# A change to a kernel

A Trainium2 kernel in Tile for eight cores. Each change is traced through the code before it is run; then its result is given, and at the end why.

## The inputs

From the reference program:

~~~python
kernel_name = 'mk_macaron_d2_jaxref_r4_62ea2a'
~~~

The reference program's inputs, by name, type and shape, before any split over the cores:

~~~text
L0_attn_x: bfloat16 [2, 2048, 256]
L0_attn_Wq: bfloat16 [256, 256]
L0_attn_Wk: bfloat16 [256, 256]
L0_attn_Wv: bfloat16 [256, 256]
L0_attn_Wo: bfloat16 [256, 256]
L0_ffn_gate_w: bfloat16 [2, 256]
L0_ffn_w1: bfloat16 [2, 256, 1024]
L0_ffn_b1: bfloat16 [2, 1024]
L0_ffn_w2: bfloat16 [2, 1024, 256]
L0_ffn_b2: bfloat16 [2, 256]
L0_ffn_sw1: bfloat16 [256, 1024]
L0_ffn_sb1: bfloat16 [1024]
L0_ffn_sw2: bfloat16 [1024, 256]
L0_ffn_sb2: bfloat16 [256]
L1_attn_W_qkv: bfloat16 [256, 256]
L1_attn_W_o: bfloat16 [256, 256]
L1_ffn_w_gate: bfloat16 [704, 256]
L1_ffn_w_up: bfloat16 [704, 256]
L1_ffn_w_down: bfloat16 [256, 704]
~~~

## The kernel

This version passes the check below. Parts that the changes do not touch are left out, as marked.

~~~python
import concourse.bass as bass
from concourse import mybir
F32 = mybir.dt.float32
BF = mybir.dt.bfloat16
U16 = mybir.dt.uint16
I32 = mybir.dt.int32
ENGS = (mybir.EngineType.PE, mybir.EngineType.Activation, mybir.EngineType.DVE)
SAFE_NORM2 = 440.0
SHIFT = 40.0
A = mybir.AluOpType
AF = mybir.ActivationFunctionType
AX = mybir.AxisListType
PSUM = bass.MemoryType.PSUM
RG = [list(range(8))]
ALL8 = ("core_a", "core_b", "hbm")
def input_shard_spec():
    return {
        "L0_attn_x": (None, ALL8, None),
        "L1_ffn_w_gate": (ALL8, None),
        "L1_ffn_w_up": (ALL8, None),
        "L1_ffn_w_down": (ALL8, None),
    }
class K:
    def __init__(self, tc, ins, outs):
        self.tc, self.nc, self.ins, self.out = tc, tc.nc, ins, outs[0]
        self.flip = 0
        self.flag = [None, None]
    def evac(self, out, in_):
        self.flip ^= 1
        if self.flip:
            self.nc.vector.tensor_copy(out, in_)
        else:
            self.nc.scalar.copy(out, in_)
    def bcast(self, dst, src, pattern, rearrange=False):
        with self.tc.collective(replica_groups=RG, shared_outs=[dst], sems=1) as cc:
            (recv,) = cc.sems
            kw = {"rearrange": pattern} if rearrange else {"repeat": pattern}
            inc = cc.remote_dma_broadcast_einops(dst, src, remote_sem=recv, **kw)
            cc.wait_inc(recv, inc, acquire=[dst])
    def setup(self):
        nc, ins, cp = self.nc, self.ins, self.cp
        v, g = nc.vector, nc.gpsimd
        self.x = []
        for b in range(2):
            xb = cp.tile([128, 2, 256], BF, name=f"xin{b}")
            nc.sync.dma_start(out=xb[:], in_=ins["L0_attn_x"][b].rearrange("(t p) f -> p t f", p=128))
            self.x.append(xb)
        gw = cp.tile([128, 2, 256], BF, name="gw")
        nc.scalar.dma_start(out=gw[:], in_=ins["L0_ffn_gate_w"][:, :].unsqueeze(0).to_broadcast([128, 2, 256]))
        bl = cp.tile([24, 128], BF, name="bl")
        nc.scalar.dma_start(out=bl[0:8, :], in_=ins["L0_ffn_sb1"][:].rearrange("(c p) -> c p", p=128))
        nc.scalar.dma_start(out=bl[8:24, :], in_=ins["L0_ffn_b1"][:, :].rearrange("e (c p) -> (e c) p", p=128))
        self.w1 = cp.tile([128, 3, 2, 1024], BF, name="w1")
        self.w2 = cp.tile([128, 24, 256], BF, name="w2")
# ... lines 55 to 60 left out
        b2 = cp.tile([128, 3, 256], BF, name="b2")
# ... lines 62 to 64 left out
        for k, n in enumerate(("L0_attn_Wk", "L0_attn_Wv", "L0_attn_Wq", "L0_attn_Wo", "L1_attn_W_qkv", "L1_attn_W_o")):
            if k == 0:
                wt = self.wk.tile([128, 6, 512], BF, name="wt", tag="big", bufs=2)
# ... lines 68 to 70 left out
        wgu = cp.tile([88, 2, 256], BF, name="wgu")
        nc.sync.dma_start(out=wgu[:, 0], in_=ins["L1_ffn_w_gate"][:, :])
        nc.sync.dma_start(out=wgu[:, 1], in_=ins["L1_ffn_w_up"][:, :])
        wdn = cp.tile([32, 704], BF, name="wdn")
        nc.sync.dma_start(out=wdn[:], in_=ins["L1_ffn_w_down"][:, :])
        self.wgu_l, self.wdn_l = wgu, wdn
        idn = cp.tile([128, 128], BF, name="idn")
        g.memset(idn[:], 0.0)
        g.affine_select(idn[:], idn[:], pattern=[[-1, 128]], compare_op=A.not_equal, fill=1.0, base=0, channel_multiplier=1)
        self.idn = idn
        ex = cp.tile([128, 3], F32, name="ex")
        g.memset(ex[:], -0.5)
        g.memset(ex[:, 2:3], -SHIFT)
        self.ex = ex
        gd = cp.tile([128, 256], F32, name="gd")
        v.tensor_tensor(gd[:], gw[:, 1], gw[:, 0], A.subtract)
        self.gd = gd
        pb = self.psum("mB", BF)
        nc.tensor.transpose(pb[:, 0:24], bl[:], idn[0:24, 0:24])
        self.b1 = cp.tile([128, 24], F32, name="b1")
        v.tensor_copy(self.b1[:], pb[:, 0:24])
        hb = cp.tile([128, 256], F32, name="hb")
        g.tensor_tensor(hb[:], b2[:, 0], b2[:, 1], A.add)
        g.tensor_tensor(hb[:], hb[:], b2[:, 2], A.add)
        g.tensor_scalar(hb[:], hb[:], 0.5, None, A.mult)
        self.hb = hb
    def setup2(self):
        nc, cp = self.nc, self.cp
        v, g = nc.vector, nc.gpsimd
        cm = cp.tile([128, 128], BF, name="cm")
# ... lines 101 to 103 left out
        sm = cp.tile([128, 16, 17], BF, name="sm")
# ... lines 105 to 111 left out
        pm = cp.tile([128, 2], F32, name="pm")
        pmt = cp.tile([128, 8], F32, name="pmt")
# ... lines 114 to 119 left out
        tab = cp.tile([128, 8, 8], BF, name="tab")
# ... lines 121 to 124 left out
        w8 = cp.tile([128, 8], F32, name="w8")
        v.tensor_copy(w8[:], tab[:].rearrange("p a b -> p (a b)")[:, bass.ds(pid * 8, 8)])
        wi = cp.tile([128, 8, 128], BF, name="wi")
# ... lines 128 to 131 left out
        self.wkv = cp.tile([128, 2, 512], BF, name="wkv")
        self.wq = cp.tile([128, 2, 256], BF, name="wq")
        self.wo = cp.tile([128, 2, 256], BF, name="wo")
        self.wqkv1 = cp.tile([128, 2, 256], BF, name="wqkv1")
        self.wo1 = cp.tile([128, 2, 256], BF, name="wo1")
        dst = {
            "L0_attn_Wk": self.wkv[:, :, 0:256], "L0_attn_Wv": self.wkv[:, :, 256:512], "L0_attn_Wq": self.wq[:],
            "L0_attn_Wo": self.wo[:], "L1_attn_W_qkv": self.wqkv1[:], "L1_attn_W_o": self.wo1[:],
        }
# ... lines 141 to 148 left out
        wk = self.wk
        gq = wk.tile([88, 512], BF, name="gq", tag="ET", bufs=3)
        yield from self.quant(self.wgu_l[:].rearrange("p a b -> p (a b)"), gq[:], 88, 512)
        dq = wk.tile([32, 704], BF, name="dq", tag="ET", bufs=3)
        yield from self.quant(self.wdn_l[:], dq[:], 32, 704)
        gt = cp.tile([128, 4, 88], BF, name="gt")
# ... lines 155 to 158 left out
        dt = cp.tile([128, 6, 32], BF, name="dt")
        nc.gpsimd.memset(dt[:, 5], 0.0)
        p = self.psum("mB", BF)
        for k in range(6):
            n = 128 if k < 5 else 64
            nc.tensor.transpose(p[0:n, k * 32:k * 32 + 32], dq[:, k * 128:k * 128 + n], self.idn[0:32, 0:32])
        nc.vector.tensor_copy(dt[:, 0:5], p[:, 0:160].rearrange("p (a b) -> p a b", b=32))
        nc.vector.tensor_copy(dt[0:64, 5], p[0:64, 160:192])
        self.gT = cp.tile([128, 8, 4, 88], BF, name="gT")
        self.dT = cp.tile([128, 8, 6, 32], BF, name="dT")
        self.bcast(self.gT[:], gt[:], "R p a b -> S p R a b")
        self.bcast(self.dT[:], dt[:], "R p a b -> S p R a b")
        yield
    def psum(self, tag, dt=F32):
        bufs = {"mA": 3, "mB": 2, "tA": 2, "acc": 1}[tag]
        n = 512 if dt == F32 else 1024
        return self.ps.tile([128, n], dt, name="ps_" + tag, tag=tag, bufs=bufs)
    def quant(self, h, out, np_, n):
        nc, wk = self.nc, self.wk
        v = nc.vector
        nb = n // 16
        C = 1.5 * 2.0 ** 22
        blk = lambda ap: ap.rearrange("p (n k) -> p n k", k=16)
        am = wk.tile([128, nb], F32, name="q_am", bufs=2)[0:np_]
        v.tensor_reduce(am, blk(h), AX.X, A.max, apply_absolute_value=True)
        s = wk.tile([128, nb], F32, name="q_s", bufs=2)[0:np_]
        v.tensor_scalar(s, am, 1.0 / 6.0, 1e-12, A.mult, A.max)
        rs = wk.tile([128, nb], F32, name="q_rs", bufs=2)[0:np_]
        v.reciprocal(rs, s)
        ns = wk.tile([128, nb], F32, name="q_ns", bufs=2)[0:np_]
        v.tensor_scalar(ns, s, -1.0, None, A.mult)
        z = wk.tile([128, n], F32, name="q_z", bufs=2)[0:np_]
        v.tensor_tensor(blk(z), blk(h), rs.unsqueeze(2).to_broadcast([np_, nb, 16]), A.mult)
        y = wk.tile([128, n], BF, name="q_y", bufs=2)[0:np_]
        nc.scalar.mul(y, z, 2.0 ** 22)
        yield
        yi = y.bitcast(U16)
        v.tensor_scalar(yi, yi, 0x7F80, 0x0040, A.bitwise_and, A.bitwise_or)
        u = wk.tile([128, n], F32, name="q_u", bufs=2)[0:np_]
        v.scalar_tensor_tensor(u, y, C, z, A.max, A.add)
        d = wk.tile([128, n], BF, name="q_d", bufs=2)[0:np_]
        v.scalar_tensor_tensor(d, y, C, u, A.max, A.subtract)
        nc.gpsimd.tensor_tensor(blk(out), blk(d), ns.unsqueeze(2).to_broadcast([np_, nb, 16]), A.mult)
        yield
    def ln_stats(self, x):
        nc, wk = self.nc, self.wk
        st = wk.tile([128, 2, 6], F32, name="ln_st", bufs=2)
        mv = wk.tile([128, 2, 2], F32, name="ln_mv", bufs=4)
        ve = wk.tile([128, 2], F32, name="ln_ve", bufs=2)
        rs = wk.tile([128, 2], F32, name="ln_rs", bufs=4)
        for t in range(2):
            nc.vector.bn_stats(st[:, t], x[:, t])
            nc.vector.bn_aggr(mv[:, t], st[:, t])
        nc.vector.tensor_scalar(ve[:], mv[:, :, 1], 1e-5, None, A.add)
        nc.gpsimd.tensor_tensor(rs[:], ve[:], self.ex[:, 0:2], A.pow)
        return mv, rs
    def transpose2(self, dst, src, tag, eng="v"):
        nc = self.nc
        p = self.psum(tag, BF)
        for kc in range(2):
            for t in range(2):
                nc.tensor.transpose(p[:, kc * 256 + t * 128:kc * 256 + t * 128 + 128],
                                    src[:, t, kc * 128:kc * 128 + 128], self.idn[:])
        pv = p[:, 0:512].rearrange("p (a b) -> p a b", a=2)
        if eng == "v":
            nc.vector.tensor_copy(dst, pv)
        else:
            nc.scalar.copy(dst, pv)
    def ffn0(self, b):
        nc, wk = self.nc, self.wk
        v = nc.vector
        x = self.x[b]
        mv, rs = self.ln_stats(x)
        gs = wk.tile([128, 2], F32, name="gs", bufs=2)
        junk = wk.tile([128, 256], F32, name="junk", bufs=1)
        xT = wk.tile([128, 3, 2, 256], BF, name="xT", bufs=2)
        sc = wk.tile([128, 3, 2], F32, name="sc", bufs=2)
        def variant(e, r):
            xn = wk.tile([128, 2, 256], BF, name="xn", bufs=3)
            for t in range(2):
                v.tensor_scalar(xn[:, t], x[:, t], mv[:, t, 0:1], r[:, t:t + 1], A.subtract, A.mult)
            self.transpose2(xT[:, e], xn, "tA", "s" if e == 1 else "v")
        variant(0, rs)
        yield
        for t in range(2):
            v.scalar_tensor_tensor(junk[:], x[:, t], mv[:, t, 0:1], self.gd[:], A.subtract, A.mult, accum_out=gs[:, t:t + 1])
        v.scalar_tensor_tensor(sc[:, 2], gs[:], 0.0, rs[:], A.is_gt, A.mult)
        v.tensor_tensor(sc[:, 1], rs[:], sc[:, 2], A.subtract)
        variant(1, sc[:, 1])
        yield
        variant(2, sc[:, 2])
        yield
        xb = wk.tile([128, 2, 256], F32, name="xb", tag="xo", bufs=6)
        for t in range(2):
            nc.gpsimd.tensor_tensor(xb[:, t], x[:, t], self.hb[:], A.add)
        hT = wk.tile([128, 24, 256], BF, name="hT", tag="big", bufs=2)
        for e in range(3):
            for q in range(4):
                m = self.psum("mA")
                for j in range(2):
                    hc = q * 2 + j
                    for kc in range(2):
                        nc.tensor.matmul(m[:, j * 256:j * 256 + 256], self.w1[:, e, kc, hc * 128:hc * 128 + 128], xT[:, e, kc],
                                         start=kc == 0, stop=kc == 1)
                for j in range(2):
                    c = e * 8 + q * 2 + j
                    if j:
                        v.tensor_scalar(hT[:, c], m[:, 256:512], self.b1[:, c:c + 1], 0.0, A.add, A.max)
                    else:
                        nc.scalar.activation(hT[:, c], m[:, 0:256], AF.Relu, bias=self.b1[:, c:c + 1])
                yield
        xo = wk.tile([128, 2, 256], F32, name="xo", tag="xo", bufs=6)
        for t in range(2):
            a = self.psum("mA" if t else "acc")
            for c in range(24):
                nc.tensor.matmul(a[:, 0:256], hT[:, c, t * 128:t * 128 + 128], self.w2[:, c], start=c == 0, stop=c == 23)
                if c % 8 == 7:
                    yield
            v.scalar_tensor_tensor(xo[:, t], a[:, 0:256], 0.5, xb[:, t], A.mult, A.add)
        self.x[b] = xo
    def attn0(self, b):
        nc, wk = self.nc, self.wk
        v, s = nc.vector, nc.scalar
        x = self.x[b]
        mv, rs = self.ln_stats(x)
        xn = wk.tile([128, 2, 256], BF, name="xn", bufs=3)
        for t in range(2):
            v.tensor_scalar(xn[:, t], x[:, t], mv[:, t, 0:1], rs[:, t:t + 1], A.subtract, A.mult)
        xT = wk.tile([128, 2, 256], BF, name="xTa", bufs=2)
        self.transpose2(xT[:], xn, "mB", "s")
        yield
        ktok = wk.tile([128, 2, 256], BF, name="ktok", bufs=2)
        va = self.va[b]
        for t in range(2):
# ... lines 293 to 295 left out
            mn = wk.tile([128, 256], F32, name="mn1", bufs=2)
# ... lines 297 to 301 left out
        st = self.psum("mB")
        sb = wk.tile([128, 2, 272], BF, name="sb", bufs=2)
# ... lines 304 to 309 left out
        sg = wk.tile([128, 8, 272], BF, name="sg", tag="net", bufs=2)
        self.bcast(sg[:], sb[:, 1], "R p f -> S p R f")
        yield
        kT = wk.tile([128, 2, 256], BF, name="kT", bufs=2)
# ... lines 314 to 319 left out
        mn = wk.tile([128, 512], F32, name="mn", tag="mnx", bufs=2)
# ... lines 321 to 323 left out
        qT = wk.tile([128, 2, 256], BF, name="qT", bufs=2)
        v.scalar_tensor_tensor(qT[:].rearrange("p a b -> p (a b)"), m[:], 0.0, mn[:], A.max, A.add)
        qm = wk.tile([128, 2, 2, 256], BF, name="qm", bufs=2)
# ... lines 327 to 329 left out
        Am = wk.tile([128, 2, 4, 4, 128], BF, name="Am", tag="big", bufs=2)
# ... lines 331 to 347 left out
        pb = wk.tile([128, 272], BF, name="pb", bufs=2)
        s.copy(pb[:], pp[:, 0:272])
        yield
        xo = wk.tile([128, 2, 256], F32, name="xo", tag="xo", bufs=6)
        for t in range(2):
# ... lines 353 to 364 left out
            den = wk.tile([128, 16], F32, name="den", bufs=2)
            v.tensor_scalar(den[:], ov[:, :, 16], 1e-6, None, A.max)
            v.reciprocal(den[:], den[:])
            on = wk.tile([128, 256], BF, name="on", bufs=2)
# ... lines 369 to 372 left out
            yield
        self.x[b] = xo
    def proj_add(self, on, w, xin, xout, tag):
        nc, wk = self.nc, self.wk
        p = self.psum(tag, BF)
        for fc in range(2):
            nc.tensor.transpose(p[:, fc * 128:fc * 128 + 128], on[:, fc * 128:fc * 128 + 128], self.idn[:])
        oT = wk.tile([128, 256], BF, name="oT", bufs=2)
        nc.scalar.copy(oT[:], p[:, 0:256])
        m = self.psum(tag)
        for fc in range(2):
            nc.tensor.matmul(m[:, 0:256], oT[:, fc * 128:fc * 128 + 128], w[:, fc], start=fc == 0, stop=fc == 1)
        nc.vector.tensor_tensor(xout, m[:, 0:256], xin, A.add)
    def ffn1_tile(self, b, t, x, xT, xo, tg, last):
        nc, wk = self.nc, self.wk
        v, s = nc.vector, nc.scalar
        h = wk.tile([128, 704], F32, name="h", bufs=2)
        for ih in range(2):
            ms = [self.psum(tg), self.psum(tg)]
            for gu in range(2):
                for kc in range(2):
                    nc.tensor.matmul(ms[gu][:, 0:352].rearrange("p (r n) -> p r n", r=4), xT[:, kc, t * 128:t * 128 + 128],
                                     self.gT[:, ih * 4:ih * 4 + 4, gu * 2 + kc], start=kc == 0, stop=kc == 1)
            th = wk.tile([128, 352], F32, name="th", bufs=2)
            s.activation(th[:], ms[0][:, 0:352], AF.Tanh, scale=0.5)
            v.scalar_tensor_tensor(th[:], th[:], 1.0, ms[0][:, 0:352], A.add, A.mult)
            v.scalar_tensor_tensor(h[:, ih * 352:ih * 352 + 352], th[:], 0.5, ms[1][:, 0:352], A.mult, A.mult)
            yield
        hq = wk.tile([128, 704], BF, name="hq", bufs=2)
        yield from self.quant(h[:], hq[:], 128, 704)
        p = self.psum(tg, BF)
        for k in range(6):
            n = 128 if k < 5 else 64
            nc.tensor.transpose(p[0:n, k * 128:k * 128 + 128], hq[:, k * 128:k * 128 + n], self.idn[:])
        hqT = wk.tile([128, 6, 128], BF, name="hqT", bufs=2)
        s.copy(hqT[:, 0:5], p[:, 0:640].rearrange("p (a b) -> p a b", b=128))
        v.tensor_copy(hqT[0:64, 5], p[0:64, 640:768])
        yield
        m = self.psum(tg)
        for k in range(6):
            n = 128 if k < 5 else 64
            nc.tensor.matmul(m[:, 0:256].rearrange("p (r n) -> p r n", r=8), hqT[0:n, k], self.dT[0:n, :, k],
                             start=k == 0, stop=k == 5)
        v.scalar_tensor_tensor(xo[:, t], m[:, 0:256], 0.5, x[:, t], A.mult, A.add)
        if last:
            fin = wk.tile([128, 8, 256], BF, name="fin", tag="net", bufs=2)
            self.bcast(fin[:], xo[:, t], "R p f -> S p R f")
            nc.sync.dma_start(out=self.out[b].rearrange("(r t p) f -> p t r f", t=2, p=128)[:, t], in_=fin[:])
        yield
    def ffn1(self, b, last=False, tags=("mB", "mB")):
        nc, wk = self.nc, self.wk
        v, s = nc.vector, nc.scalar
        x = self.x[b]
        mv, rs = self.ln_stats(x)
        xo = wk.tile([128, 2, 256], BF if last else F32, name="xob" if last else "xo", tag="xob" if last else "xo",
                     bufs=2 if last else 6)
        xq = wk.tile([128, 2, 256], BF, name="xq", bufs=2)
        xf = wk.tile([128, 2, 256], F32, name="xf", tag="mnx", bufs=2)
        for t in range(2):
            v.tensor_scalar(xf[:, t], x[:, t], mv[:, t, 0:1], rs[:, t:t + 1], A.subtract, A.mult)
        yield
        yield from self.quant(xf[:].rearrange("p t f -> p (t f)"), xq[:].rearrange("p t f -> p (t f)"), 128, 512)
        xT = wk.tile([128, 2, 256], BF, name="xTa", bufs=2)
        self.transpose2(xT[:], xq, tags[0], "s")
        yield
        g0 = self.ffn1_tile(b, 0, x, xT, xo, tags[0], last)
        g1 = self.ffn1_tile(b, 1, x, xT, xo, tags[1], last)
        for st in range(9):
            if st < 6:
                next(g0)
            if st >= 2 + 0 and st - 2 < 6:
                next(g1)
            yield
        for g_ in (g0, g1):
            for _ in g_:
                pass
        self.x[b] = xo
    def attn1_in(self, b, tg="mB"):
        nc, wk = self.nc, self.wk
        v, s = nc.vector, nc.scalar
        x = self.x[b]
        mv, rs = self.ln_stats(x)
        xn = wk.tile([128, 2, 256], BF, name="xn", bufs=3)
        for t in range(2):
            v.tensor_scalar(xn[:, t], x[:, t], mv[:, t, 0:1], rs[:, t:t + 1], A.subtract, A.mult)
        xT = wk.tile([128, 2, 256], BF, name="xTa", bufs=2)
        self.transpose2(xT[:], xn, tg, "s")
        yield
        m = self.psum(tg)
        qs = wk.tile([128, 2, 256], BF, name="qs", bufs=2)
        for t in range(2):
            for kc in range(2):
                nc.tensor.matmul(m[:, t * 256:t * 256 + 256], xT[:, kc, t * 128:t * 128 + 128], self.wqkv1[:, kc],
                                 start=kc == 0, stop=kc == 1)
        s.copy(qs[:].rearrange("p a b -> p (a b)"), m[:])
        qr = wk.tile([128, 16, 32], BF, name="qr", bufs=2)
        self.bcast(qr[:].rearrange("p (r t) f -> p r t f", t=2), qs[:], "R p t (S f) -> S p R t f", rearrange=True)
        yield
        xp = self.xp[b]
        v.tensor_copy(xp[:].rearrange("p i (h d) -> p i h d", h=2)[:, :, :, 0:16], qr[:].rearrange("p i (h d) -> p i h d", h=2))
        for c in range(2):
            p = self.psum(tg, BF)
            for i in range(8):
                nc.tensor.transpose(p[0:64, i * 128:i * 128 + 128], xp[:, c * 8 + i], self.idn[:])
            v.tensor_copy(self.XT[b][0][0:16, c * 1024:c * 1024 + 1024], p[0:16, :])
            s.copy(self.XT[b][1][32:48, c * 1024:c * 1024 + 1024], p[32:48, :])
        self.guard(b, tg)
        yield
    def guard(self, b, tg):
        nc, wk = self.nc, self.wk
        v = nc.vector
        xh = self.xp[b][:].rearrange("p i (h d) -> p i h d", h=2)[:, :, :, 0:16]
        sq = wk.tile([128, 512], F32, name="sq", tag="mnx", bufs=2)
        sv = sq[:].rearrange("p (i h d) -> p i h d", i=16, h=2)
        v.tensor_tensor(sv, xh, xh, A.mult)
        n2 = wk.tile([128, 32], F32, name="n2", tag="junk", bufs=1)
        v.tensor_reduce(n2[:], sq[:].rearrange("p (a d) -> p a d", d=16), AX.X, A.add)
        mx = wk.tile([128, 1], BF, name="mx", tag="n1", bufs=2)
        v.tensor_reduce(mx[:], n2[:], AX.X, A.max)
        p = self.psum(tg, BF)
        nc.tensor.transpose(p[0:1, 0:128], mx[:], self.idn[:])
        m1 = wk.tile([1, 1], F32, name="m1", tag="n1", bufs=2)
        v.tensor_reduce(m1[:], p[0:1, 0:128], AX.X, A.max)
        fl = self.cp.tile([1, 1], I32, name=f"fl{b}")
        v.tensor_scalar(fl[:], m1[:], SAFE_NORM2, None, A.is_gt)
        self.flag[b] = nc.values_load(fl[0:1, 0:1], engines=ENGS, min_val=0, max_val=1)
    def attn1_safe(self, b, ao):
        nc, wk = self.nc, self.wk
        v, s = nc.vector, nc.scalar
        xp = self.xp[b]
        for h in range(2):
            XT = self.XT[b][h]
            for i in range(16):
                mx = wk.tile([128, 4], F32, name="smx", tag="den", bufs=2)
                q = XT[:, i * 128:i * 128 + 128]
                for c in range(4):
                    m = self.psum("mA")
                    nc.tensor.matmul(m[:], q, XT[:, c * 512:c * 512 + 512], start=True, stop=True)
                    v.tensor_reduce(mx[:, c:c + 1], m[:], AX.X, A.max)
                nm = wk.tile([128, 1], F32, name="snm", tag="n1", bufs=2)
                v.tensor_reduce(nm[:], mx[:], AX.X, A.max)
                v.tensor_scalar(nm[:], nm[:], -0.25, None, A.mult)
                a = self.psum("acc")
                for c in range(4):
                    m = self.psum("mA")
                    nc.tensor.matmul(m[:], q, XT[:, c * 512:c * 512 + 512], start=True, stop=True)
                    E = wk.tile([128, 512], BF, name="Eu", bufs=4)
                    s.activation(E[:], m[:], AF.Exp, scale=0.25, bias=nm[:])
                    p = self.psum("tA", BF)
                    for k in range(4):
                        nc.tensor.transpose(p[:, k * 128:k * 128 + 128], E[:, k * 128:k * 128 + 128], self.idn[:])
                    T = wk.tile([128, 512], BF, name="ETu", bufs=3)
                    v.tensor_copy(T[:], p[:, 0:512])
                    for k in range(4):
                        j = c * 4 + k
                        nc.tensor.matmul(a[:, 0:17], T[:, k * 128:k * 128 + 128], xp[:, j, h * 32:h * 32 + 17],
                                         start=j == 0, stop=j == 15)
                den = wk.tile([128, 1], F32, name="sden", tag="n1", bufs=2)
                v.reciprocal(den[:], a[:, 16:17])
                v.tensor_scalar(ao[:, i, h * 16:h * 16 + 16], a[:, 0:16], den[:], None, A.mult)
    def attn1(self, b):
        nc, wk = self.nc, self.wk
        v, s = nc.vector, nc.scalar
        xp = self.xp[b]
        blocks = [(i, j) for i in range(16) for j in range(i, 16)]
        groups = [blocks[k:k + 4] for k in range(0, 136, 4)]
        G = len(groups)
        units = [(h, k) for h in range(2) for k in range(G)]
        ao = wk.tile([128, 16, 32], BF, name="ao", bufs=2)
        V = lambda i, h: xp[:, i, h * 32:h * 32 + 17]
        acc = {}
        def pv(lhsT, h, src, dst):
            first = h not in acc
            if first:
                acc[h] = self.psum("acc")
            nc.tensor.matmul(acc[h][:, dst * 17:dst * 17 + 17], lhsT, V(src, h), start=first, stop=True,
                             skip_group_check=True)
        def scores(h, gr):
            XT = self.XT[b][h]
            m = self.psum("mA")
            k = 0
            while k < 4:
                i, j = gr[k]
                n = 1
                while k + n < 4 and gr[k + n][0] == i:
                    n += 1
                nc.tensor.matmul(m[:, k * 128:(k + n) * 128], XT[:, i * 128:i * 128 + 128],
                                 XT[:, j * 128:(j + n) * 128], start=True, stop=True, skip_group_check=True)
                k += n
            E = wk.tile([128, 512], BF, name="Eu", bufs=4)
            s.activation(E[:], m[:], AF.Exp, scale=0.25, bias=self.ex[:, 2:3])
            return E
        def part1(h, gr, E):
            p = self.psum("tA", BF)
            off = []
            for k, (i, j) in enumerate(gr):
                e = E[:, k * 128:k * 128 + 128]
                if i != j:
                    n = len(off)
                    nc.tensor.transpose(p[:, n * 128:n * 128 + 128], e, self.idn[:])
                    off.append((i, j))
                pv(e, h, i, j)
            T = wk.tile([128, 512], BF, name="ETu", bufs=3)
            if off:
                v.tensor_copy(T[:, 0:len(off) * 128], p[:, 0:len(off) * 128])
            return T, off
        def part2(h, T, off):
            for n, (i, j) in enumerate(off):
                pv(T[:, n * 128:n * 128 + 128], h, j, i)
        def finish(h):
            ov = acc[h][:, 0:272].rearrange("p (i d) -> p i d", d=17)
            den = wk.tile([128, 16], F32, name="den", bufs=2)
            v.reciprocal(den[:], ov[:, :, 16])
            v.tensor_tensor(ao[:, :, h * 16:h * 16 + 16], ov[:, :, 0:16], den[:].unsqueeze(2).to_broadcast([128, 16, 16]), A.mult)
        Es, Ts = {}, {}
        N = len(units)
        for k in range(N + 3):
            if k < N:
                Es[k] = scores(units[k][0], groups[units[k][1]])
            if 0 <= k - 2 < N:
                h, g_ = units[k - 2]
                Ts[k - 2] = part1(h, groups[g_], Es.pop(k - 2))
            if 0 <= k - 3 < N:
                h, g_ = units[k - 3]
                part2(h, *Ts.pop(k - 3))
                if g_ == G - 1:
                    finish(h)
            yield
        with self.tc.If(self.flag[b] > 0, preferred_fallthrough_block=False):
            self.attn1_safe(b, ao)
        ar = wk.tile([128, 2, 256], BF, name="ar", bufs=2)
        self.bcast(ar[:], ao[:], "R p (S t) f -> S p t (R f)", rearrange=True)
        self.ar = ar
        yield
    def attn1_out(self, b, tg="mB"):
        wk = self.wk
        ar = self.ar
        xo = wk.tile([128, 2, 256], F32, name="xo", tag="xo", bufs=6)
        for t in range(2):
            self.proj_add(ar[:, t], self.wo1, self.x[b][:, t], xo[:, t], tg)
            yield
        self.x[b] = xo
    def run(self):
        nc, tc = self.nc, self.tc
        with tc.tile_pool(name="cp", bufs=1) as cp, tc.tile_pool(name="wk", bufs=2) as wk, \
                tc.tile_pool(name="ps", bufs=1, space=PSUM) as ps:
            self.cp, self.wk, self.ps = cp, wk, ps
            self.setup()
            self.va = [cp.tile([128, 2, 16, 17], BF, name=f"va{b}") for b in range(2)]
            self.xp = [cp.tile([128, 16, 64], BF, name=f"xp{b}") for b in range(2)]
            self.XT = [[cp.tile([128, 2048], BF, name=f"XT{b}{h}") for h in range(2)] for b in range(2)]
            def chain(*gens):
                for g_ in gens:
                    yield from g_()
            def merge(*pairs):
                st = [[g_, n, 0] for g_, n in pairs]
                while st:
                    e = min(st, key=lambda q: (q[2] + 0.5) / q[1])
                    try:
                        next(e[0])
                        e[2] += 1
                    except StopIteration:
                        st.remove(e)
            def misc():
                for b in range(2):
                    nc.gpsimd.memset(self.va[b][:, :, :, 16:17], 1.0)
                yield
                for b in range(2):
                    nc.gpsimd.memset(self.xp[b][:], 0.0)
                    nc.gpsimd.memset(self.xp[b][:].rearrange("p i (h d) -> p i h d", h=2)[:, :, :, 16:17], 1.0)
                    for h in range(2):
                        nc.gpsimd.memset(self.XT[b][h][:], 0.0)
                    yield
            f0 = self.ffn0(0)
            for _ in range(3):
                next(f0)
            f1 = self.ffn0(1)
            merge((f0, 18), (chain(self.setup2, misc), 10))
            merge((f1, 21), (self.attn0(0), 15))
            merge((self.ffn0(0), 21), (self.attn0(1), 15))
            merge((self.ffn0(1), 21), (chain(lambda: self.ffn1(0), lambda: self.attn1_in(0)), 16))
            merge((self.attn1(0), 72), (chain(lambda: self.ffn1(1), lambda: self.attn1_in(1)), 16))
            merge((self.attn1(1), 72), (chain(lambda: self.attn1_out(0), lambda: self.ffn1(0, last=True)), 24))
            merge((chain(lambda: self.attn1_out(1), lambda: self.ffn1(1, last=True, tags=("mA", "mB"))), 20))
def kernel(tc, ins, outs):
    K(tc, ins, outs).run()
~~~

## The check

Each version is built for the chip and then run in the instruction-level simulator with its race detector on. The run must end, and the outputs must be finite and agree with the reference within bounds. A version can fail by a data race, a semaphore race, a deadlock, NaN or inf, wrong values, a read of memory that it has not written, or a refusal by the build. The simulator fills memory that was never written with NaN and refuses most reads of bytes that still belong to an earlier tile. Tile gives a tile its slot at its first write; tiles of one tag take their slots in the order in which the code first writes them, while other ready work may be reordered; a deadlock over slots is found when the kernel is built.

## Change 1, to the kernel above

~~~diff
--- before.py
+++ after.py
@@ -25,6 +25,8 @@
         self.tc, self.nc, self.ins, self.out = tc, tc.nc, ins, outs[0]
         self.flip = 0
         self.flag = [None, None]
+        self.ao = [None, None]
+        self.ar = {}
     def evac(self, out, in_):
         self.flip ^= 1
         if self.flip:
@@ -78,9 +80,10 @@
         g.memset(idn[:], 0.0)
         g.affine_select(idn[:], idn[:], pattern=[[-1, 128]], compare_op=A.not_equal, fill=1.0, base=0, channel_multiplier=1)
         self.idn = idn
-        ex = cp.tile([128, 3], F32, name="ex")
+        ex = cp.tile([128, 4], F32, name="ex")
         g.memset(ex[:], -0.5)
-        g.memset(ex[:, 2:3], -SHIFT)
+        g.memset(ex[:, 2:3], 0.5)
+        g.memset(ex[:, 3:4], -SHIFT)
         self.ex = ex
         gd = cp.tile([128, 256], F32, name="gd")
         v.tensor_tensor(gd[:], gw[:, 1], gw[:, 0], A.subtract)
@@ -170,35 +173,36 @@
         self.bcast(self.dT[:], dt[:], "R p a b -> S p R a b")
         yield
     def psum(self, tag, dt=F32):
-        bufs = {"mA": 3, "mB": 2, "tA": 2, "acc": 1}[tag]
+        bufs = 2
         n = 512 if dt == F32 else 1024
         return self.ps.tile([128, n], dt, name="ps_" + tag, tag=tag, bufs=bufs)
-    def quant(self, h, out, np_, n):
+    def quant(self, h, out, np_, n, sd=None, rs=None):
         nc, wk = self.nc, self.wk
         v = nc.vector
         nb = n // 16
-        C = 1.5 * 2.0 ** 22
         blk = lambda ap: ap.rearrange("p (n k) -> p n k", k=16)
+        rep = lambda ap: ap.unsqueeze(2).to_broadcast([np_, nb, 16])
         am = wk.tile([128, nb], F32, name="q_am", bufs=2)[0:np_]
         v.tensor_reduce(am, blk(h), AX.X, A.max, apply_absolute_value=True)
         s = wk.tile([128, nb], F32, name="q_s", bufs=2)[0:np_]
-        v.tensor_scalar(s, am, 1.0 / 6.0, 1e-12, A.mult, A.max)
-        rs = wk.tile([128, nb], F32, name="q_rs", bufs=2)[0:np_]
-        v.reciprocal(rs, s)
-        ns = wk.tile([128, nb], F32, name="q_ns", bufs=2)[0:np_]
-        v.tensor_scalar(ns, s, -1.0, None, A.mult)
+        if sd is None:
+            v.tensor_scalar(s, am, 1.0 / 6.0, 1e-12, A.mult, A.max)
+        else:
+            v.tensor_scalar(s, am, 1.0 / 6.0, sd, A.mult, A.max)
+        r = wk.tile([128, nb], F32, name="q_rs", bufs=2)[0:np_]
+        v.reciprocal(r, s)
+        if sd is not None:
+            v.tensor_scalar(s, s, rs, None, A.mult)
         z = wk.tile([128, n], F32, name="q_z", bufs=2)[0:np_]
-        v.tensor_tensor(blk(z), blk(h), rs.unsqueeze(2).to_broadcast([np_, nb, 16]), A.mult)
-        y = wk.tile([128, n], BF, name="q_y", bufs=2)[0:np_]
-        nc.scalar.mul(y, z, 2.0 ** 22)
-        yield
-        yi = y.bitcast(U16)
-        v.tensor_scalar(yi, yi, 0x7F80, 0x0040, A.bitwise_and, A.bitwise_or)
-        u = wk.tile([128, n], F32, name="q_u", bufs=2)[0:np_]
-        v.scalar_tensor_tensor(u, y, C, z, A.max, A.add)
-        d = wk.tile([128, n], BF, name="q_d", bufs=2)[0:np_]
-        v.scalar_tensor_tensor(d, y, C, u, A.max, A.subtract)
-        nc.gpsimd.tensor_tensor(blk(out), blk(d), ns.unsqueeze(2).to_broadcast([np_, nb, 16]), A.mult)
+        v.scalar_tensor_tensor(blk(z), blk(h), 64.0, rep(r), A.mult, A.mult)
+        m = wk.tile([128, n], BF, name="q_m", bufs=2)[0:np_]
+        v.tensor_scalar(m.bitcast(U16), z.bitcast(U16)[:, 1::2], 0x7F80, 0x0040, A.bitwise_and, A.bitwise_or)
+        v.tensor_scalar(m, m, 96.0, None, A.max)
+        yield
+        u = wk.tile([128, n], BF, name="q_u", bufs=2)[0:np_]
+        v.scalar_tensor_tensor(u, z, 1.0 / 64.0, m, A.mult, A.add)
+        v.tensor_tensor(u, u, m, A.subtract)
+        nc.gpsimd.tensor_tensor(blk(out), blk(u), rep(s), A.mult)
         yield
     def ln_stats(self, x):
         nc, wk = self.nc, self.wk
@@ -269,7 +273,7 @@
                 yield
         xo = wk.tile([128, 2, 256], F32, name="xo", tag="xo", bufs=6)
         for t in range(2):
-            a = self.psum("mA" if t else "acc")
+            a = self.psum("acc")
             for c in range(24):
                 nc.tensor.matmul(a[:, 0:256], hT[:, c, t * 128:t * 128 + 128], self.w2[:, c], start=c == 0, stop=c == 23)
                 if c % 8 == 7:
@@ -383,20 +387,46 @@
         for fc in range(2):
             nc.tensor.matmul(m[:, 0:256], oT[:, fc * 128:fc * 128 + 128], w[:, fc], start=fc == 0, stop=fc == 1)
         nc.vector.tensor_tensor(xout, m[:, 0:256], xin, A.add)
-    def ffn1_tile(self, b, t, x, xT, xo, tg, last):
+    def ffn1_tile(self, b, t, xo, tg, silu, last):
         nc, wk = self.nc, self.wk
         v, s = nc.vector, nc.scalar
+        x = self.x[b][:, t]
+        st = wk.tile([128, 6], F32, name="f_st", bufs=2)
+        mv = wk.tile([128, 2], F32, name="f_mv", bufs=2)
+        ve = wk.tile([128, 2], F32, name="f_ve", bufs=2)
+        rs = wk.tile([128, 2], F32, name="f_rs", bufs=4)
+        v.bn_stats(st[:], x)
+        v.bn_aggr(mv[:], st[:])
+        v.tensor_scalar(ve[:], mv[:, 1:2].to_broadcast([128, 2]), 1e-5, None, A.add)
+        nc.gpsimd.tensor_tensor(rs[:], ve[:], self.ex[:, 1:3], A.pow)
+        xc = wk.tile([128, 256], F32, name="xc", bufs=2)
+        v.tensor_scalar(xc[:], x, mv[:, 0:1], None, A.subtract)
+        sd = wk.tile([128, 1], F32, name="f_sd", bufs=2)
+        v.tensor_scalar(sd[:], rs[:, 1:2], 1e-12, None, A.mult)
+        xq = wk.tile([128, 256], BF, name="xq", bufs=2)
+        yield
+        yield from self.quant(xc[:], xq[:], 128, 256, sd[:], rs[:, 0:1])
+        p = self.psum(tg, BF)
+        for kc in range(2):
+            nc.tensor.transpose(p[:, kc * 128:kc * 128 + 128], xq[:, kc * 128:kc * 128 + 128], self.idn[:])
+        xT = wk.tile([128, 2, 128], BF, name="xTf", bufs=2)
+        s.copy(xT[:], p[:, 0:256].rearrange("p (a b) -> p a b", a=2))
+        yield
         h = wk.tile([128, 704], F32, name="h", bufs=2)
         for ih in range(2):
             ms = [self.psum(tg), self.psum(tg)]
             for gu in range(2):
                 for kc in range(2):
-                    nc.tensor.matmul(ms[gu][:, 0:352].rearrange("p (r n) -> p r n", r=4), xT[:, kc, t * 128:t * 128 + 128],
+                    nc.tensor.matmul(ms[gu][:, 0:352].rearrange("p (r n) -> p r n", r=4), xT[:, kc],
                                      self.gT[:, ih * 4:ih * 4 + 4, gu * 2 + kc], start=kc == 0, stop=kc == 1)
             th = wk.tile([128, 352], F32, name="th", bufs=2)
-            s.activation(th[:], ms[0][:, 0:352], AF.Tanh, scale=0.5)
-            v.scalar_tensor_tensor(th[:], th[:], 1.0, ms[0][:, 0:352], A.add, A.mult)
-            v.scalar_tensor_tensor(h[:, ih * 352:ih * 352 + 352], th[:], 0.5, ms[1][:, 0:352], A.mult, A.mult)
+            if silu:
+                s.activation(th[:], ms[0][:, 0:352], AF.Silu)
+                v.tensor_tensor(h[:, ih * 352:ih * 352 + 352], th[:], ms[1][:, 0:352], A.mult)
+            else:
+                s.activation(th[:], ms[0][:, 0:352], AF.Tanh, scale=0.5)
+                v.scalar_tensor_tensor(th[:], th[:], 1.0, ms[0][:, 0:352], A.add, A.mult)
+                v.scalar_tensor_tensor(h[:, ih * 352:ih * 352 + 352], th[:], 0.5, ms[1][:, 0:352], A.mult, A.mult)
             yield
         hq = wk.tile([128, 704], BF, name="hq", bufs=2)
         yield from self.quant(h[:], hq[:], 128, 704)
@@ -413,37 +443,23 @@
             n = 128 if k < 5 else 64
             nc.tensor.matmul(m[:, 0:256].rearrange("p (r n) -> p r n", r=8), hqT[0:n, k], self.dT[0:n, :, k],
                              start=k == 0, stop=k == 5)
-        v.scalar_tensor_tensor(xo[:, t], m[:, 0:256], 0.5, x[:, t], A.mult, A.add)
+        v.scalar_tensor_tensor(xo, m[:, 0:256], 0.5, x, A.mult, A.add)
         if last:
             fin = wk.tile([128, 8, 256], BF, name="fin", tag="net", bufs=2)
-            self.bcast(fin[:], xo[:, t], "R p f -> S p R f")
+            self.bcast(fin[:], xo, "R p f -> S p R f")
             nc.sync.dma_start(out=self.out[b].rearrange("(r t p) f -> p t r f", t=2, p=128)[:, t], in_=fin[:])
         yield
-    def ffn1(self, b, last=False, tags=("mB", "mB")):
-        nc, wk = self.nc, self.wk
-        v, s = nc.vector, nc.scalar
-        x = self.x[b]
-        mv, rs = self.ln_stats(x)
+    def ffn1(self, b, last=False, tags=("mB", "mB"), silu=False, lag=3):
+        wk = self.wk
         xo = wk.tile([128, 2, 256], BF if last else F32, name="xob" if last else "xo", tag="xob" if last else "xo",
                      bufs=2 if last else 6)
-        xq = wk.tile([128, 2, 256], BF, name="xq", bufs=2)
-        xf = wk.tile([128, 2, 256], F32, name="xf", tag="mnx", bufs=2)
-        for t in range(2):
-            v.tensor_scalar(xf[:, t], x[:, t], mv[:, t, 0:1], rs[:, t:t + 1], A.subtract, A.mult)
-        yield
-        yield from self.quant(xf[:].rearrange("p t f -> p (t f)"), xq[:].rearrange("p t f -> p (t f)"), 128, 512)
-        xT = wk.tile([128, 2, 256], BF, name="xTa", bufs=2)
-        self.transpose2(xT[:], xq, tags[0], "s")
-        yield
-        g0 = self.ffn1_tile(b, 0, x, xT, xo, tags[0], last)
-        g1 = self.ffn1_tile(b, 1, x, xT, xo, tags[1], last)
-        for st in range(9):
-            if st < 6:
-                next(g0)
-            if st >= 2 + 0 and st - 2 < 6:
-                next(g1)
-            yield
-        for g_ in (g0, g1):
+        gs = [self.ffn1_tile(b, t, xo[:, t], tags[t], silu, last) for t in range(2)]
+        for k in range(10 + lag):
+            for t in range(2):
+                if 0 <= k - t * lag < 10:
+                    next(gs[t])
+            yield
+        for g_ in gs:
             for _ in g_:
                 pass
         self.x[b] = xo
@@ -496,71 +512,84 @@
         fl = self.cp.tile([1, 1], I32, name=f"fl{b}")
         v.tensor_scalar(fl[:], m1[:], SAFE_NORM2, None, A.is_gt)
         self.flag[b] = nc.values_load(fl[0:1, 0:1], engines=ENGS, min_val=0, max_val=1)
-    def attn1_safe(self, b, ao):
+    def attn1_safe(self, b, t, ao):
         nc, wk = self.nc, self.wk
         v, s = nc.vector, nc.scalar
         xp = self.xp[b]
         for h in range(2):
             XT = self.XT[b][h]
-            for i in range(16):
-                mx = wk.tile([128, 4], F32, name="smx", tag="den", bufs=2)
-                q = XT[:, i * 128:i * 128 + 128]
+            for r in range(8):
+                q = XT[:, (2 * r + t) * 128:(2 * r + t) * 128 + 128]
+                def score(c):
+                    m = self.psum("mB")
+                    nc.tensor.matmul(m[:], q, XT[:, c * 512:c * 512 + 512], start=True, stop=True)
+                    return m
+                mx = wk.tile([128, 5], F32, name="s_mx", bufs=1)
                 for c in range(4):
-                    m = self.psum("mA")
-                    nc.tensor.matmul(m[:], q, XT[:, c * 512:c * 512 + 512], start=True, stop=True)
-                    v.tensor_reduce(mx[:, c:c + 1], m[:], AX.X, A.max)
-                nm = wk.tile([128, 1], F32, name="snm", tag="n1", bufs=2)
-                v.tensor_reduce(nm[:], mx[:], AX.X, A.max)
-                v.tensor_scalar(nm[:], nm[:], -0.25, None, A.mult)
-                a = self.psum("acc")
+                    v.tensor_reduce(mx[:, c:c + 1], score(c)[:], AX.X, A.max)
+                v.tensor_reduce(mx[:, 4:5], mx[:, 0:4], AX.X, A.max)
+                v.tensor_scalar(mx[:, 4:5], mx[:, 4:5], -0.25, None, A.mult)
+                o = wk.tile([128, 18], F32, name="s_o", bufs=1)
                 for c in range(4):
-                    m = self.psum("mA")
-                    nc.tensor.matmul(m[:], q, XT[:, c * 512:c * 512 + 512], start=True, stop=True)
-                    E = wk.tile([128, 512], BF, name="Eu", bufs=4)
-                    s.activation(E[:], m[:], AF.Exp, scale=0.25, bias=nm[:])
-                    p = self.psum("tA", BF)
+                    m = score(c)
+                    E = wk.tile([128, 512], BF, name="s_E", bufs=1)
+                    s.activation(E[:], m[:], AF.Exp, scale=0.25, bias=mx[:, 4:5])
+                    p = self.psum("mB", BF)
                     for k in range(4):
                         nc.tensor.transpose(p[:, k * 128:k * 128 + 128], E[:, k * 128:k * 128 + 128], self.idn[:])
-                    T = wk.tile([128, 512], BF, name="ETu", bufs=3)
+                    T = wk.tile([128, 512], BF, name="s_T", bufs=1)
                     v.tensor_copy(T[:], p[:, 0:512])
+                    a = self.psum("mB")
                     for k in range(4):
-                        j = c * 4 + k
-                        nc.tensor.matmul(a[:, 0:17], T[:, k * 128:k * 128 + 128], xp[:, j, h * 32:h * 32 + 17],
-                                         start=j == 0, stop=j == 15)
-                den = wk.tile([128, 1], F32, name="sden", tag="n1", bufs=2)
-                v.reciprocal(den[:], a[:, 16:17])
-                v.tensor_scalar(ao[:, i, h * 16:h * 16 + 16], a[:, 0:16], den[:], None, A.mult)
+                        nc.tensor.matmul(a[:, 0:17], T[:, k * 128:k * 128 + 128], xp[:, c * 4 + k, h * 32:h * 32 + 17],
+                                         start=k == 0, stop=k == 3)
+                    if c:
+                        v.tensor_tensor(o[:, 0:17], a[:, 0:17], o[:, 0:17], A.add)
+                    else:
+                        v.tensor_copy(o[:, 0:17], a[:, 0:17])
+                v.reciprocal(o[:, 17:18], o[:, 16:17])
+                v.tensor_scalar(ao[:, t, r, h * 16:h * 16 + 16], o[:, 0:16], o[:, 17:18], None, A.mult)
     def attn1(self, b):
         nc, wk = self.nc, self.wk
         v, s = nc.vector, nc.scalar
         xp = self.xp[b]
-        blocks = [(i, j) for i in range(16) for j in range(i, 16)]
-        groups = [blocks[k:k + 4] for k in range(0, 136, 4)]
-        G = len(groups)
-        units = [(h, k) for h in range(2) for k in range(G)]
-        ao = wk.tile([128, 16, 32], BF, name="ao", bufs=2)
+        P = [2 * r for r in range(8)]
+        Q = [2 * r + 1 for r in range(8)]
+        rows = [(i, P[a:] + Q) for a, i in enumerate(P)]
+        early = [(i, j) for i, js in rows for j in js]
+        late = [(Q[a], j) for a in range(8) for j in Q[a:]]
+        units = []
+        for part in (early, late):
+            for h in range(2):
+                units += [(h, part[k:k + 4]) for k in range(0, len(part), 4)]
+        NE = 2 * (len(early) // 4)
+        N = len(units)
+        ao = wk.tile([128, 2, 8, 32], BF, name="ao", bufs=2)
+        self.ao[b] = ao
         V = lambda i, h: xp[:, i, h * 32:h * 32 + 17]
-        acc = {}
+        XTt = lambda h: self.XT[b][h][:].rearrange("p (r t c) -> p t r c", t=2, c=128)
+        acc = [None, None]
         def pv(lhsT, h, src, dst):
-            first = h not in acc
+            t, r = dst % 2, dst // 2
+            first = acc[t] is None
             if first:
-                acc[h] = self.psum("acc")
-            nc.tensor.matmul(acc[h][:, dst * 17:dst * 17 + 17], lhsT, V(src, h), start=first, stop=True,
+                acc[t] = self.psum("acc")
+            nc.tensor.matmul(acc[t][:, (h * 8 + r) * 17:(h * 8 + r) * 17 + 17], lhsT, V(src, h), start=first, stop=True,
                              skip_group_check=True)
         def scores(h, gr):
             XT = self.XT[b][h]
             m = self.psum("mA")
             k = 0
-            while k < 4:
+            while k < len(gr):
                 i, j = gr[k]
                 n = 1
-                while k + n < 4 and gr[k + n][0] == i:
+                while k + n < len(gr) and gr[k + n] == (i, j + 2 * n):
                     n += 1
                 nc.tensor.matmul(m[:, k * 128:(k + n) * 128], XT[:, i * 128:i * 128 + 128],
-                                 XT[:, j * 128:(j + n) * 128], start=True, stop=True, skip_group_check=True)
+                                 XTt(h)[:, j % 2, j // 2:j // 2 + n], start=True, stop=True, skip_group_check=True)
                 k += n
             E = wk.tile([128, 512], BF, name="Eu", bufs=4)
-            s.activation(E[:], m[:], AF.Exp, scale=0.25, bias=self.ex[:, 2:3])
+            s.activation(E[:], m[:], AF.Exp, scale=0.25, bias=self.ex[:, 3:4])
             return E
         def part1(h, gr, E):
             p = self.psum("tA", BF)
@@ -579,39 +608,61 @@
         def part2(h, T, off):
             for n, (i, j) in enumerate(off):
                 pv(T[:, n * 128:n * 128 + 128], h, j, i)
-        def finish(h):
-            ov = acc[h][:, 0:272].rearrange("p (i d) -> p i d", d=17)
-            den = wk.tile([128, 16], F32, name="den", bufs=2)
-            v.reciprocal(den[:], ov[:, :, 16])
-            v.tensor_tensor(ao[:, :, h * 16:h * 16 + 16], ov[:, :, 0:16], den[:].unsqueeze(2).to_broadcast([128, 16, 16]), A.mult)
+        def finish(t):
+            ov = acc[t][:, 0:272].rearrange("p (h r d) -> p h r d", h=2, d=17)
+            den = wk.tile([128, 2, 8], F32, name="den", bufs=2)
+            v.reciprocal(den[:], ov[:, :, :, 16])
+            for h in range(2):
+                v.tensor_tensor(ao[:, t, :, h * 16:h * 16 + 16], ov[:, h, :, 0:16],
+                                den[:, h].unsqueeze(2).to_broadcast([128, 8, 16]), A.mult)
         Es, Ts = {}, {}
-        N = len(units)
         for k in range(N + 3):
             if k < N:
-                Es[k] = scores(units[k][0], groups[units[k][1]])
+                Es[k] = scores(*units[k])
             if 0 <= k - 2 < N:
-                h, g_ = units[k - 2]
-                Ts[k - 2] = part1(h, groups[g_], Es.pop(k - 2))
+                Ts[k - 2] = part1(*units[k - 2], Es.pop(k - 2))
             if 0 <= k - 3 < N:
-                h, g_ = units[k - 3]
-                part2(h, *Ts.pop(k - 3))
-                if g_ == G - 1:
-                    finish(h)
-            yield
+                part2(units[k - 3][0], *Ts.pop(k - 3))
+                if k - 3 == NE - 1:
+                    finish(0)
+                if k - 3 == N - 1:
+                    finish(1)
+            yield
+    def attn1_send(self, b, ts):
+        ao = self.ao[b]
         with self.tc.If(self.flag[b] > 0, preferred_fallthrough_block=False):
-            self.attn1_safe(b, ao)
-        ar = wk.tile([128, 2, 256], BF, name="ar", bufs=2)
-        self.bcast(ar[:], ao[:], "R p (S t) f -> S p t (R f)", rearrange=True)
-        self.ar = ar
-        yield
-    def attn1_out(self, b, tg="mB"):
+            for t in ts:
+                self.attn1_safe(b, t, ao)
+        for t in ts:
+            ar = self.wk.tile([128, 256], BF, name="ar", bufs=2)
+            self.bcast(ar[:].rearrange("p (r f) -> p r f", r=8), ao[:, t], "R p S f -> S p R f", rearrange=True)
+            self.ar[b, t] = ar
+    def attn1_out(self, b, t, xo, tg="mB"):
+        self.proj_add(self.ar[b, t][:], self.wo1, self.x[b][:, t], xo[:, t], tg)
+    def tail(self, b, tags=("mB", "mB"), silu=False):
         wk = self.wk
-        ar = self.ar
         xo = wk.tile([128, 2, 256], F32, name="xo", tag="xo", bufs=6)
-        for t in range(2):
-            self.proj_add(ar[:, t], self.wo1, self.x[b][:, t], xo[:, t], tg)
-            yield
-        self.x[b] = xo
+        xb = wk.tile([128, 2, 256], BF, name="xob", bufs=2)
+        if b == 0:
+            self.attn1_send(b, (0, 1))
+            yield
+        for t in range(2):
+            if b == 1:
+                self.attn1_send(b, (t,))
+                yield
+            self.attn1_out(b, t, xo, tags[t])
+            yield
+            if t == 1:
+                self.x[b] = xo
+        gs = [self.ffn1_tile(b, t, xb[:, t], tags[t], silu, True) for t in range(2)]
+        for k in range(13):
+            for t in range(2):
+                if 0 <= k - t * 3 < 10:
+                    next(gs[t])
+            yield
+        for g_ in gs:
+            for _ in g_:
+                pass
     def run(self):
         nc, tc = self.nc, self.tc
         with tc.tile_pool(name="cp", bufs=1) as cp, tc.tile_pool(name="wk", bufs=2) as wk, \
@@ -650,9 +701,10 @@
             merge((f0, 18), (chain(self.setup2, misc), 10))
             merge((f1, 21), (self.attn0(0), 15))
             merge((self.ffn0(0), 21), (self.attn0(1), 15))
-            merge((self.ffn0(1), 21), (chain(lambda: self.ffn1(0), lambda: self.attn1_in(0)), 16))
-            merge((self.attn1(0), 72), (chain(lambda: self.ffn1(1), lambda: self.attn1_in(1)), 16))
-            merge((self.attn1(1), 72), (chain(lambda: self.attn1_out(0), lambda: self.ffn1(0, last=True)), 24))
-            merge((chain(lambda: self.attn1_out(1), lambda: self.ffn1(1, last=True, tags=("mA", "mB"))), 20))
+            merge((self.ffn0(1), 21), (chain(lambda: self.ffn1(0, tags=("mB", "tA"), silu=True), lambda: self.attn1_in(0)), 16))
+            merge((self.attn1(0), 72), (chain(lambda: self.ffn1(1), lambda: self.attn1_in(1)), 13))
+            merge((self.attn1(1), 72), (self.tail(0), 18))
+            for _ in self.tail(1, silu=True):
+                pass
 def kernel(tc, ins, outs):
     K(tc, ins, outs).run()
~~~

### Trace

1. Hunks in order.
- `__init__`: adds `self.ao` and `self.ar`.
- `ex`: 3 to 4 columns; 0.5 in column 2, `-SHIFT` moved to column 3.
- `psum`: each tag gets 2 slots.
- `quant`: new rounding through bf16, `z` read as U16 with step 2, optional `sd`/`rs`; `q_ns`, `q_y`, `q_d` go, `q_m` comes, `q_u` becomes BF.
- `ffn0`: both output tiles on `acc`.
- `ffn1_tile`/`ffn1`: statistics and input quantisation per tile, `xc`, `xTf`, optional `Silu`, lag 3.
- `attn1_safe`: per parity `t`, private tiles, PSUM tag `mB` only.
- `attn1`: even tiles P and odd tiles Q, early and late units, `acc` per parity.
- `attn1_send`, `attn1_out`, `tail`: the exchange is split per `t`.
- `run`: the last merge calls `tail(0)`, and a plain loop runs `tail(1)`.

2. PSUM: the old sum is 3+2+2+1 = 8; the new is 4 tags × 2 = 8. Each tile is 2 KiB (512 F32 or 1024 BF), one bank. It fits the eight banks.

3. `ex`: is any column read with its old meaning? `g.memset(ex[:], -0.5)` leaves columns 0 and 1 at -0.5; `ln_stats` reads `0:2`. The new code reads `1:3` = (-0.5, 0.5), so `rs[:,0]` is the reciprocal deviation and `rs[:,1]` the deviation. The bias reads `3:4`. All four columns are written on one engine, with Tile ordering the overlapping writes.

4. `quant` arithmetic. `z` = 64·h·r. The high half of each fp32 word is element 1, 3, ..., so `[:, 1::2]` gives n values. `& 0x7F80 | 0x0040` gives +1.5·2^E. Trial z/64 = 5.2: z = 332.8, E = 8, m = 384; the sum 389.2 lies in [256, 512), where bf16 step is 2, giving 390, and 390-384 = 6. FP4 values near are 4 and 6, so 6 is right. Trial 0.3: m is raised to 96, step 0.5, 96.3 rounds to 96.5, giving 0.5; right. Trial -2.4: z = -153.6, E = 7, m = 192, step 1, 189.6 gives 190, result -2; right. Ties go to even because m/step is even. A value of 0 gives a tiny m, raised to 96, result 0. The old negative `ns` is gone together with the old reversed subtraction, so the sign agrees.

5. `sd` path: s = max(am/6, std·1e-12), r = 1/s, then `v.tensor_scalar(s, s, rs, None, A.mult)` follows the reciprocal. The output is q·s·rstd, equal to quantising the normalised row, whose floor was 1e-12. `s` is rewritten before GpSimd reads it; Tile orders both. An operand pair of an immediate and a [P,1] pointer is an ordinary scalar pair. `z.bitcast(U16)` changes element size; the U16 start is 2 bytes in, which is element-aligned, and the Trainium skill's SBUF page allows that. Whether the builder's bitcast widens the last dimension is not settled by the printed lines; the old bitcast kept the size.

6. `ffn1_tile` yields: 1 + 2 + 1 + 2 + 2 + 1 + 1 = 10, matching `range(10 + lag)`. Does a slot stay held over a yield on `mB`? `p` is copied before its yield, both `ms` are consumed before theirs, `m` is read by the last stt. Thus two slots suffice with both generators on `mB`, or one on `tA` beside `ffn0`. The second quant of t=0 is at trips 6, 7; t=1 quantises at 4, 5 and 9, 10. `q_z`, `q_m` need one live slot at a time. `h` and `hqT` have two slots for two tiles.

7. `x = self.x[b][:, t]` is evaluated at the first `next`. In `ffn1`, `self.x[b] = xo` comes after the loop, so both tiles read the old x. In `tail`, `self.x[b] = xo` is set at t == 1, before any `next(gs[t])`. Right in both.

8. Units: early has (8+...+1)+64 = 100 blocks per head, 25 groups; `NE` = 50. Late has 36, 9 groups; N = 68. Is `acc[0]` complete at unit 49? P destinations come from (P,P) and, via `part2`, from (P,Q); late blocks are (Q,Q) only. Yes. `finish(0)` follows `part2` of unit 49, `finish(1)` follows unit 67. Blocks per ordered pair: (P,P) upper plus transpose, (P,Q) both ways, (Q,Q) upper plus transpose; each once.

9. Accumulation: `acc[0]` opens at (0,0); `acc[1]` opens at group 2, (0,1). Only the first matmul of a bank has `start=True`; both heads share the bank in disjoint columns, (h·8+r)·17, last column 272. The Trainium skill's PSUM page states that later writes find bits clear and overwrite, then add. That is the first safe idiom. A second `start` per head would have erased head 0, but `first = acc[t] is None` prevents it. Two live `acc` tiles take both slots; batch 1 waits for `finish` of batch 0, emitted earlier.

10. `scores`: `XTt(h)[:, j % 2, j // 2:j // 2 + n]` is [128, n, 128], into a flat `m[:, k*128:(k+n)*128]`. Does the builder demand equal ranks? The element counts agree, at most 512. The other matmuls with a 3-D moving operand rearrange their output. This is an open risk of a refusal. Data: the order n then c fills blocks j, j+2, ..., as `gr` lists them; row 0 breaks between 14 and 1 because 16 ≠ 1.

11. Exchange: `ao[:, t]` is [128, 8, 32], S = r, where the token tile is 2r+t, as the old `(S t)`. `ar` receives p, R, f, the old `(R f)`. `ar` now has four uses over two slots, so remote writes meet a reused slot. The tag `net` already has six such uses over two slots through the same `bcast` with `shared_outs`, and Tile's collectives carry ready signals that peers wait for, which covers the reuse. The `If` holds no collective, so a diverging flag does not change collective order.

12. `attn1_safe`: PE, ACT and DVE only, the three in `ENGS`. m, p, a on `mB` each die before a third is needed: `E` frees m, `T` frees p. `o` is written at c == 0 before it is read; one PSUM input per add. It runs after `attn1(b)` has emitted both finishes, so its values win.

13. Space: growth is `xc` 2048, `xTf` 1024, `s_E`+`s_T` 2048 and small tiles; shrinkage is `q_d` 2816, `q_u` 2816, `xq` 1024, `ar` 1024. Net smaller.

14. `attn0` is partly left out, so its demand on the two `mA` slots cannot be checked. `Silu` is a listed activation and equals the tanh form it replaces.

15. No fault follows from the printed lines. The riskiest new access is the shared accumulator bank per parity, closed by `first = acc[t] is None`; the remaining doubt is a refusal over the bitcast or the matmul ranks. The forecast is a pass.

Verdict before the run: it passes the check (chance of passing: 75 in 100).

### Result

The version passed the check.

## Why change 1 passed

A near version deadlocked:

~~~text
concourse.bass_interp.DeadlockException: Deadlock detected!
Tile Eu_3240 (needed by I-3220, BassTileConditionalBlock from kernel.py::631) is waiting for a slot of tag 'Eu' (without tag= or offset=, a tile's tag is its name) of pool 'wk' (bufs=4); only 2 of that tag's slots are held (by Eu_3212, Eu_3216), but this control-flow block can't start until as many are free as its body uses.
If the tiles on a line above must be live at the same time, raise bufs= for their tag or give some of them another tag.
[cut]
~~~

From that version to this one:

~~~diff
--- before.py
+++ after.py
@@ -520,32 +520,34 @@
             XT = self.XT[b][h]
             for r in range(8):
-                i = 2 * r + t
-                mx = wk.tile([128, 4], F32, name="smx", tag="den", bufs=2)
-                q = XT[:, i * 128:i * 128 + 128]
+                q = XT[:, (2 * r + t) * 128:(2 * r + t) * 128 + 128]
+                def score(c):
+                    m = self.psum("mB")
+                    nc.tensor.matmul(m[:], q, XT[:, c * 512:c * 512 + 512], start=True, stop=True)
+                    return m
+                mx = wk.tile([128, 5], F32, name="s_mx", bufs=1)
                 for c in range(4):
-                    m = self.psum("mA")
-                    nc.tensor.matmul(m[:], q, XT[:, c * 512:c * 512 + 512], start=True, stop=True)
-                    v.tensor_reduce(mx[:, c:c + 1], m[:], AX.X, A.max)
-                nm = wk.tile([128, 1], F32, name="snm", tag="n1", bufs=2)
-                v.tensor_reduce(nm[:], mx[:], AX.X, A.max)
-                v.tensor_scalar(nm[:], nm[:], -0.25, None, A.mult)
-                a = self.psum("acc")
+                    v.tensor_reduce(mx[:, c:c + 1], score(c)[:], AX.X, A.max)
+                v.tensor_reduce(mx[:, 4:5], mx[:, 0:4], AX.X, A.max)
+                v.tensor_scalar(mx[:, 4:5], mx[:, 4:5], -0.25, None, A.mult)
+                o = wk.tile([128, 18], F32, name="s_o", bufs=1)
                 for c in range(4):
-                    m = self.psum("mA")
-                    nc.tensor.matmul(m[:], q, XT[:, c * 512:c * 512 + 512], start=True, stop=True)
-                    E = wk.tile([128, 512], BF, name="Eu", bufs=4)
-                    s.activation(E[:], m[:], AF.Exp, scale=0.25, bias=nm[:])
-                    p = self.psum("tA", BF)
+                    m = score(c)
+                    E = wk.tile([128, 512], BF, name="s_E", bufs=1)
+                    s.activation(E[:], m[:], AF.Exp, scale=0.25, bias=mx[:, 4:5])
+                    p = self.psum("mB", BF)
                     for k in range(4):
                         nc.tensor.transpose(p[:, k * 128:k * 128 + 128], E[:, k * 128:k * 128 + 128], self.idn[:])
-                    T = wk.tile([128, 512], BF, name="ETu", bufs=3)
+                    T = wk.tile([128, 512], BF, name="s_T", bufs=1)
                     v.tensor_copy(T[:], p[:, 0:512])
+                    a = self.psum("mB")
                     for k in range(4):
-                        j = c * 4 + k
-                        nc.tensor.matmul(a[:, 0:17], T[:, k * 128:k * 128 + 128], xp[:, j, h * 32:h * 32 + 17],
-                                         start=j == 0, stop=j == 15)
-                den = wk.tile([128, 1], F32, name="sden", tag="n1", bufs=2)
-                v.reciprocal(den[:], a[:, 16:17])
-                v.tensor_scalar(ao[:, t, r, h * 16:h * 16 + 16], a[:, 0:16], den[:], None, A.mult)
+                        nc.tensor.matmul(a[:, 0:17], T[:, k * 128:k * 128 + 128], xp[:, c * 4 + k, h * 32:h * 32 + 17],
+                                         start=k == 0, stop=k == 3)
+                    if c:
+                        v.tensor_tensor(o[:, 0:17], a[:, 0:17], o[:, 0:17], A.add)
+                    else:
+                        v.tensor_copy(o[:, 0:17], a[:, 0:17])
+                v.reciprocal(o[:, 17:18], o[:, 16:17])
+                v.tensor_scalar(ao[:, t, r, h * 16:h * 16 + 16], o[:, 0:16], o[:, 17:18], None, A.mult)
     def attn1(self, b):
         nc, wk = self.nc, self.wk
~~~

The easiest place to break is the fallback `If` in `attn1_send(0, ...)`, because `merge((self.attn1(1), 72), (self.tail(0), 18))` places it inside the other batch's pipeline. By the merge's rule, `attn1(1)` goes first at 0.5/72 and 1.5/72. Then 2.5/72 exceeds 0.5/18 and `tail(0)` runs. Two `scores` calls have been emitted by then, so two `Eu` tiles are live. Their readers, in `part1` at `k - 2`, are emitted after the `If`.

The near version's body took `name="Eu", bufs=4`. Its message states the rule: the control-flow block cannot start until as many slots are free as its body uses, and two `Eu` slots are held. Every earlier `Eu` tile has all its readers emitted before the `If`, so the holders are those two score tiles.

The passing body uses `s_mx`, `s_o`, `s_E` and `s_T`, which nothing else uses, and `self.psum("mB")`, a tag that `attn1` does not touch. Within the body two `mB` slots suffice: `E` is made from `m` before `p` is written, and `T` from `p` before `a`. Partial sums go to `o`, so no `acc` tile is needed.

The starting kernel used `Eu` in its fallback too. There the `If` followed all `N + 3` trips of the same generator, when every `Eu` reader was already emitted, and the merge partner used no `Eu`.

On a chip. No chip run of this version is shown, and a pass in the simulator leaves that open.

The trace in hindsight. The forecast was right, but its reasons only partly cover the real risk. Step 12 came nearest: it checked tile lifetimes inside the body, but not the slots held outside when the `If` of `tail(0)` starts. Step 15 then named the accumulator bank as the riskiest access.

Step 10 is false in "row 0 breaks between 14 and 1 because 16 ≠ 1". Row 0 has eight even blocks, exactly two groups of four, so the group boundary separates them. The comparison first matters in row 2, whose group holds (2,10), (2,12), (2,14), (2,1).

Step 9 overstates in "would have erased head 0": a second `start` clears the bank's written-bits and not its data, so head 0 would lose a partial sum only in columns that one of its later matmuls writes.

The pass settles the doubts of steps 5 and 10 about the bitcast and the operand ranks, and step 14's about `mA` slots in the partly omitted `attn0`.

To carry over. When a change moves a Tile `If` into a merged pipeline, list the tags its body uses and check that the slots they need are not held by tiles whose readers are emitted after the `If`. Private tags, or tags the pipeline does not touch, avoid that cycle.
